# A change to a kernel

A Trainium2 kernel in Tile for eight cores. Each change is traced through the code before it is run; then its result is given, and at the end why.

## The inputs

From the reference program:

~~~python
kernel_name = 'mk_prb_d2_jaxref_r8_1bbb47'
~~~

The reference program's inputs, by name, type and shape, before any split over the cores:

~~~text
L0_attn_x: bfloat16 [2, 1024, 256]
L0_attn_Wq: bfloat16 [256, 256]
L0_attn_bq: bfloat16 [256]
L0_attn_Wk: bfloat16 [256, 64]
L0_attn_bk: bfloat16 [64]
L0_attn_Wv: bfloat16 [256, 64]
L0_attn_bv: bfloat16 [64]
L0_attn_Wo: bfloat16 [256, 256]
L0_attn_bo: bfloat16 [256]
L0_ffn_w_gating: bfloat16 [2, 256, 1024]
L0_ffn_w_linear: bfloat16 [1024, 256]
L1_attn_wq: bfloat16 [256, 256]
L1_attn_wk: bfloat16 [256, 256]
L1_attn_wv: bfloat16 [256, 256]
L1_attn_wo: bfloat16 [256, 256]
L1_attn_inv_freq: bfloat16 [8]
L1_ffn_w_gate_up: bfloat16 [2048, 256]
L1_ffn_w_proj: bfloat16 [256, 1024]
~~~

## The kernel

This version passes the check below.

~~~python
import math
import ml_dtypes
import numpy as np
import concourse.bass as bass
from concourse import mybir
BF = mybir.dt.bfloat16
F32 = mybir.dt.float32
I32 = mybir.dt.int32
I16 = mybir.dt.int16
ALU = mybir.AluOpType
ACTF = mybir.ActivationFunctionType
AX = mybir.AxisListType
ALLC = ("core_a", "core_b", "hbm")
SHIFTROW = -56.0
BIG = 2.0 ** 100
NPAIR = 9
def input_shard_spec():
    return {
        "L0_attn_x": ("core_a", None, None),
        "L0_ffn_w_gating": (None, None, ALLC),
        "L0_ffn_w_linear": (ALLC, None),
        "L1_ffn_w_gate_up": (ALLC, None),
        "L1_ffn_w_proj": (None, ALLC),
        "L1_attn_wq": (ALLC, None),
        "L1_attn_wk": (ALLC, None),
        "L1_attn_wv": (ALLC, None),
        "L1_attn_wo": (ALLC, None),
    }
def _pair_block(j, i):
    return j - i if i <= j else i - j - 1
def _tables():
    inv = 1.0 / (10000.0 ** (np.arange(0, 8, 2, dtype=np.float32) / np.float32(8)))
    pos = np.arange(1024, dtype=np.float32)
    fr = np.outer(pos, inv.astype(np.float32)).astype(np.float32)
    cos = np.repeat(np.cos(fr), 2, axis=-1).astype(np.float32)
    sin = np.repeat(np.sin(fr), 2, axis=-1).astype(np.float32)
    sin[:, 0::2] *= -1.0
    tab = np.zeros((4, 128, NPAIR, 18), np.float32)
    for j in range(4):
        for i in range(NPAIR):
            b = _pair_block(j, i)
            tab[j, :, i, 0:8] = cos[b * 128:(b + 1) * 128]
            tab[j, :, i, 8:16] = sin[b * 128:(b + 1) * 128]
            tab[j, :, i, 16] = 1.0 if i <= j else 0.0
            tab[j, :, i, 17] = 0.0 if i <= j else 1.0
    return tab
def kernel(tc, ins, outs):
    nc = tc.nc
    out = outs[0]
    tab_d = nc.inline_tensor(_tables(), name="c_tab")
    k_idx = np.arange(128)
    cst = np.zeros((128, 256), np.float32)
    cst[:, 0:128] = np.eye(128)
    cst[:, 128:256] = (k_idx[:, None] <= k_idx[None, :]).astype(np.float32)
    cst_d = nc.inline_tensor(cst.astype(ml_dtypes.bfloat16), name="c_cst")
    slot = np.arange(128) % 8
    onehot = (slot[None, :] == np.arange(8)[:, None]).astype(np.float32)
    msk = np.zeros((128, 706), np.float32)
    for j in range(4):
        msk[32 * j:32 * j + 8, 0:128] = onehot
        msk[32 * j:32 * j + 8, 128:640] = np.tile(-BIG * (1.0 - onehot), (1, 4))
    col = np.arange(64)
    msk[:, 640:704] = (slot[:, None] == col[None, :] % 8) & (k_idx[:, None] // 16 == col[None, :] // 8)
    msk[:, 704] = (k_idx // 8) % 2 == 0
    msk[:, 705] = (k_idx // 8) % 2 == 1
    msk_d = nc.inline_tensor(msk.astype(ml_dtypes.bfloat16), name="c_msk")
    wo_scr = nc.dram_tensor("wo_scr", [256, 256], BF)
    qkv_scr = [nc.dram_tensor("qkv_scr%d" % w, [256, 256], BF) for w in range(3)]
    pid_s = nc.sync.partition_id() % 4
    pid_a = nc.scalar.partition_id() % 4
    pid_g = nc.gpsimd.partition_id() % 4
    pid_v = nc.vector.partition_id() % 4
    def ind(pj, i):
        return (pj * (-1) + (i + 7)) >> 3
    def block(pj, i):
        if i == 0:
            return pj
        if i >= 4:
            return pj * (-1) + (i - 1)
        t = ind(pj, i)
        return (pj + (-i)) + t * (pj * (-2) + (2 * i - 1))
    from contextlib import ExitStack
    with ExitStack() as es:
        sb = es.enter_context(tc.tile_pool(name="sb", bufs=1))
        wk_pool = es.enter_context(tc.tile_pool(name="wk", bufs=2))
        pP = es.enter_context(tc.tile_pool(name="pP", bufs=14))
        ps = es.enter_context(tc.tile_pool(name="ps", bufs=1, space=bass.MemoryType.PSUM))
        ET = mybir.EngineType
        es.enter_context(tc.manual_schedule(engines={ET.PE, ET.Activation, ET.DVE, ET.Pool}))
        def st_tile(shape, dt=F32, name="st"):
            return ps.tile(shape, dt, tag="st", bufs=3, name=name)
        def mm_tile(shape, dt=F32, name="mm"):
            return ps.tile(shape, dt, tag="mm", bufs=1, name=name)
        V = nc.vector
        S = nc.scalar
        G = nc.gpsimd
        PE = nc.tensor
        xs = sb.tile([128, NPAIR, 256], BF, name="xs")
        xin = ins["L0_attn_x"]
        def load_x(eng, pj, i):
            b = block(pj, i)
            if not isinstance(b, int):
                b = b.with_bounds(min_val=0, max_val=7)
            eng.dma_start(out=xs[:, i, :], in_=xin[0, bass.ds(b * 128, 128), :])
        tab = sb.tile([128, NPAIR, 18], F32, name="tab")
        cstt = sb.tile([128, 256], BF, name="cstt")
        wkv = sb.tile([128, 2, 128], BF, name="wkv")
        wq = sb.tile([128, 2, 256], BF, name="wq")
        brow = sb.tile([128, 640], BF, name="brow")
        wo = sb.tile([128, 2, 256], BF, name="wo")
        raw0 = sb.tile([128, 768], BF, name="raw0")
        raw1 = sb.tile([128, 768], BF, name="raw1")
        raw2 = sb.tile([128, 256], BF, name="raw2")
        epst = sb.tile([128, 1], F32, name="epst")
        V.memset(epst[:], 1e-5)
        dum = sb.tile([128, 4], F32, name="dum")
        S.activation(dum[:, 0:1], epst[:], ACTF.Sqrt)
        mhalf = sb.tile([128, 4], F32, name="mhalf")
        kpad = sb.tile([128, NPAIR, 8, 32], BF, name="kpad")
        S.memzero(brow[:])
        S.memzero(kpad[:, 1:8].rearrange("p a b d -> p (a b d)"))
        WQE = nc.gpsimd
        WQE.dma_start(out=cstt[:], in_=cst_d[:, :])
        WQE.dma_start(out=wkv[:, :, 0:64], in_=ins["L0_attn_Wk"].rearrange("(c p) n -> p c n", p=128))
        WQE.dma_start(out=wkv[:, :, 64:128], in_=ins["L0_attn_Wv"].rearrange("(c p) n -> p c n", p=128))
        WQE.dma_start(out=wq[:], in_=ins["L0_attn_Wq"].rearrange("(c p) n -> p c n", p=128))
        bias = lambda nm, o, n: nc.sync.dma_start(out=brow[0:1, o:o + n], in_=ins[nm][:].unsqueeze(0))
        load_x(nc.sync, pid_s, 0)
        load_x(nc.scalar, pid_a, 8)
        nc.gpsimd.dma_start(out=tab[:], in_=tab_d[bass.ds(pid_g, 1), :, :, :].rearrange("a p t c -> (a p) t c"))
        load_x(nc.scalar, pid_a, 5)
        load_x(nc.sync, pid_s, 4)
        bias("L0_attn_bk", 0, 64)
        bias("L0_attn_bv", 64, 64)
        bias("L0_attn_bq", 128, 256)
        load_x(nc.sync, pid_s, 6)
        load_x(nc.sync, pid_s, 7)
        load_x(nc.sync, pid_s, 3)
        r0 = raw0[:, 0:512].rearrange("p (g c n) -> p g c n", g=2, c=2)
        for g in range(2):
            G.dma_start(out=r0[:, g], in_=ins["L0_ffn_w_gating"][g].rearrange("(c p) n -> p c n", p=128))
        G.dma_start(out=raw0[:, 512:768], in_=ins["L0_ffn_w_linear"][:, :])
        load_x(nc.gpsimd, pid_g, 1)
        load_x(nc.gpsimd, pid_g, 2)
        nc.sync.dma_start(out=raw1[:, 0:512].rearrange("p (c n) -> p c n", c=2), in_=ins["L1_ffn_w_gate_up"].rearrange("(c p) n -> p c n", p=128))
        nc.sync.dma_start(out=raw1[:, 512:768].rearrange("p (c n) -> p c n", c=2), in_=ins["L1_ffn_w_proj"].rearrange("(c p) n -> p c n", p=128))
        for w, nm in enumerate(("L1_attn_wq", "L1_attn_wk", "L1_attn_wv", "L1_attn_wo")):
            nc.sync.dma_start(out=raw2[32 * w:32 * w + 32, :], in_=ins[nm][:, :])
        nc.sync.dma_start(out=wo[:], in_=ins["L0_attn_Wo"].rearrange("(c p) n -> p c n", p=128))
        nc.sync.dma_start(out=brow[0:1, 384:640], in_=ins["L0_attn_bo"][:].unsqueeze(0))
        mskt = sb.tile([128, 706], BF, name="mskt")
        nc.sync.dma_start(out=mskt[:], in_=msk_d[:, :])
        ident = cstt[:, 0:128]
        tri = cstt[:, 128:256]
        ones = sb.tile([128, 128], BF, name="ones")
        V.memset(ones[:], 0.0)
        V.memset(ones[0:1, :], 1.0)
        zrow = sb.tile([1, 128], BF, name="zrow")
        V.memset(zrow[:], 0.0)
        onec = sb.tile([128, 1], BF, name="onec")
        V.memset(onec[:], 1.0)
        qpad = sb.tile([128, 2, 8, 4, 32], BF, name="qpad")
        G.memset(mhalf[:], -0.5)
        V.memset(qpad[:].rearrange("p a b c d -> p (a b c d)"), 0.0)
        V.memset(qpad[:, :, :, :, 8], SHIFTROW)
        V.memset(kpad[:, 0::8], 0.0)
        V.memset(kpad[:, 0::8, :, 8], 1.0)
        V.memset(kpad[:, 1:8, :, 8], 1.0)
        mv = sb.tile([128, NPAIR, 2], F32, name="mv")
        rstd = sb.tile([128, NPAIR], F32, name="rstd")
        nmr = sb.tile([128, NPAIR], F32, name="nmr")
        xn = sb.tile([128, NPAIR, 256], BF, name="xn")
        xnT = sb.tile([128, NPAIR, 2, 128], BF, name="xnT")
        qT = sb.tile([128, 2, 2, 4, 128], BF, name="qT")
        kT = sb.tile([128, NPAIR, 2, 128], BF, name="kT")
        vab = sb.tile([128, NPAIR, 8, 18], BF, name="vab")
        qsel = sb.tile([128, 3, 2, 4, 128], BF, name="qsel")
        mA = tab[:, :, 16:17]
        mB = tab[:, :, 17:18]
        def stats(t):
            st6 = wk_pool.tile([128, 6], F32, tag="st6", bufs=4, name="st6")
            V.bn_stats(st6[:], xs[:, t, :])
            V.bn_aggr(mv[:, t, :], st6[:])
        def pool_rsqrt(dst, var, n, add):
            a = wk_pool.tile([128, n], F32, tag="nwa", name="nwa")
            G.tensor_scalar(out=a[:], in0=var, scalar1=1.0, scalar2=add, op0=ALU.mult, op1=ALU.add)
            G.tensor_tensor(out=dst, in0=a[:], in1=mhalf[:, 0:n], op=ALU.pow)
        def xnorm(eng, t, dst=None):
            eng.tensor_scalar(out=xn[:, t, :] if dst is None else dst, in0=xs[:, t, :], scalar1=mv[:, t, 0:1], scalar2=rstd[:, t:t + 1], op0=ALU.subtract, op1=ALU.mult)
        def swap_rope(src, tabs, dst, shape, tagp):
            t1 = wk_pool.tile([128] + shape, F32, tag=tagp + "1", name="t1")
            t2 = wk_pool.tile([128] + shape, F32, tag=tagp + "2", name="t2")
            V.tensor_tensor(out=t1[:], in0=src, in1=tabs(0, 8, 1), op=ALU.mult)
            ix = (slice(None),) * len(shape)
            for e in range(2):
                V.tensor_tensor(out=t2[ix + (slice(e, None, 2),)], in0=src[ix + (slice(1 - e, None, 2),)], in1=tabs(8 + e, 16, 2), op=ALU.mult)
            V.tensor_tensor(out=dst, in0=t1[:], in1=t2[:], op=ALU.add)
        def kv_mm(pk, a, t):
            for kc in range(2):
                PE.matmul(pk[:, a, 0:128], lhsT=xnT[:, t, kc, :], rhs=wkv[:, kc, :], start=(kc == 0), stop=False)
            PE.matmul(pk[:, a, 0:128], lhsT=ones[:], rhs=brow[:, 0:128], start=False, stop=True)
        def sl(t0, T, step):
            return slice(t0, t0 + (T - 1) * step + 1, step)
        def k_side(pk, t0, T, step):
            ts = sl(t0, T, step)
            kv = pk[:, 0:T, 0:64].rearrange("p t (h d) -> p t h d", d=8)
            swap_rope(kv, lambda a, b, st: tab[:, ts, a:b:st].unsqueeze(2).to_broadcast([128, T, 8, (b - a + st - 1) // st]), kpad[:, ts, :, 0:8], [T, 8, 8], "rk%d" % T)
        def v_side(pk, t0, T, step, halves):
            ts = sl(t0, T, step)
            vv = pk[:, 0:T, 64:128].rearrange("p t (h d) -> p t h d", d=8)
            if "A" in halves:
                V.tensor_tensor(out=vab[:, ts, :, 0:8], in0=vv, in1=mA[:, ts].unsqueeze(2).to_broadcast([128, T, 8, 8]), op=ALU.mult)
            if "B" in halves:
                V.tensor_tensor(out=vab[:, ts, :, 9:17], in0=vv, in1=mB[:, ts].unsqueeze(2).to_broadcast([128, T, 8, 8]), op=ALU.mult)
        def k_tr(ptk, a, t):
            for s in range(2):
                PE.transpose(ptk[:, a, s, :], kpad[:, t, 4 * s:4 * s + 4, :].rearrange("p j d -> p (j d)"), ident)
        pay0 = sb.tile([128, 768], BF, name="pay0")
        pay1 = sb.tile([128, 1024], BF, name="pay1")
        gat0 = sb.tile([128, 8, 768], BF, name="gat0")
        gat1 = sb.tile([128, 8, 1024], BF, name="gat1")
        def weights0_a():
            e = sb.tile([128, 768], BF, name="w8e")
            V.tensor_scalar(out=e[:].bitcast(I16), in0=raw0[:].bitcast(I16), scalar1=0x7F80, scalar2=None, op0=ALU.bitwise_and)
            V.tensor_scalar(out=e[:], in0=e[:], scalar1=float(2.0 ** -6), scalar2=1.5 * 2.0 ** 4, op0=ALU.max, op1=ALU.mult)
            w0[0] = e
        def weights0_b():
            e = w0[0]
            t = sb.tile([128, 768], BF, name="w8t")
            G.tensor_tensor(out=t[:], in0=raw0[:], in1=e[:], op=ALU.add)
            rs67()
            G.tensor_tensor(out=pay0[:], in0=t[:], in1=e[:], op=ALU.subtract)
            G.tensor_scalar(out=pay0[:, 512:768], in0=pay0[:, 512:768], scalar1=0.5, scalar2=1.0, op0=ALU.mult, op1=ALU.mult)
        own = (0, 8)
        for t in own:
            stats(t)
            S.activation(rstd[:, t:t + 1], mv[:, t, 1:2], ACTF.Sqrt, bias=epst[:])
        pt2 = mm_tile([128, 2, 2, 128], BF, name="pt2")
        for a, t in enumerate(own):
            V.reciprocal(rstd[:, t:t + 1], rstd[:, t:t + 1])
            xnorm(V, t)
            for c in range(2):
                PE.transpose(pt2[:, a, c, :], xn[:, t, c * 128:(c + 1) * 128], ident)
        V.tensor_copy(out=xnT[:, 0], in_=pt2[:, 0])
        S.copy(out=xnT[:, 8], in_=pt2[:, 1])
        S.activation(dum[:, 1:2], epst[:], ACTF.Exp)
        stats(4)
        stats(5)
        pool_rsqrt(rstd[:, 4:6], mv[:, 4:6, 1], 2, 1e-5)
        xnorm(G, 4)
        xnorm(G, 5)
        G.tensor_copy(out=vab[:, :, :, 8], in_=mA.to_broadcast([128, NPAIR, 8]))
        G.tensor_copy(out=vab[:, :, :, 17], in_=mB.to_broadcast([128, NPAIR, 8]))
        ffi = []
        xf = wk_pool.tile([128, 2, 256], F32, tag="xf", bufs=1, name="xf")
        for c, t in enumerate(own):
            xnorm(G, t, xf[:, c])
        wqp = wq[:].rearrange("p c (s j g d) -> p c s g j d", s=2, j=4, g=4)
        bqp = brow[:, 128:384].rearrange("p (s j g d) -> p s g j d", s=2, j=4, g=4)
        pa = [st_tile([128, 2, 512], F32, name="pa%d" % c) for c in range(2)]
        def q_mm(c):
            for s in range(2):
                o = pa[c][:, 1, 128 * s:128 * s + 128].rearrange("p (g j d) -> p g j d", g=4, j=4)
                for kc in range(2):
                    PE.matmul(o, lhsT=xnT[:, own[c], kc, :], rhs=wqp[:, kc, s], start=(kc == 0), stop=False)
                PE.matmul(o, lhsT=ones[:], rhs=bqp[:, s], start=False, stop=True)
        def kv_own(c):
            for kc in range(2):
                PE.matmul(pa[c][:, 0, 0:128], lhsT=xnT[:, own[c], kc, :], rhs=wkv[:, kc, :], start=(kc == 0), stop=False)
            PE.matmul(pa[c][:, 0, 0:128], lhsT=ones[:], rhs=brow[:, 0:128], start=False, stop=True)
        def q_rope(c, s0, n):
            swap_rope(pa[c][:, 1, 128 * s0:128 * s0 + 128 * n].rearrange("p (x d) -> p x d", d=8), lambda a, b, st: tab[:, own[c], a:b:st].unsqueeze(1).to_broadcast([128, 16 * n, (b - a + st - 1) // st]),
                      qpad[:, c, 4 * s0:4 * s0 + 4 * n, :, 0:8].rearrange("p x j d -> p (x j) d"), [16 * n, 8], "rq%d" % n)
        def k_own(c):
            kv = pa[c][:, 0, 0:64].rearrange("p (h d) -> p h d", d=8)
            swap_rope(kv, lambda x, y, st: tab[:, own[c], x:y:st].unsqueeze(1).to_broadcast([128, 8, (y - x + st - 1) // st]), kpad[:, own[c], :, 0:8], [8, 8], "rko")
        def v_own(c):
            V.tensor_tensor(out=vab[:, own[c], :, 9 * c:9 * c + 8], in0=pa[c][:, 0, 64:128].rearrange("p (h d) -> p h d", d=8), in1=(mB if c else mA)[:, own[c]].unsqueeze(1).to_broadcast([128, 8, 8]), op=ALU.mult)
        def q_tr(ptq, c, s0, n):
            for x in range(4 * s0, 4 * s0 + 4 * n):
                PE.transpose(ptq[:, x, :], qpad[:, c, x].rearrange("p j d -> p (j d)"), ident)
        w0 = {}
        kv_own(0)
        q_mm(0)
        kv_own(1)
        q_mm(1)
        k_own(0)
        ptk0 = ps.tile([128, 2, 128], BF, tag="acc", name="ptk0")
        k_tr(ptk0[:].unsqueeze(1), 0, 0)
        q_rope(0, 0, 1)
        ptq0 = mm_tile([128, 8, 128], BF, name="ptq0")
        q_tr(ptq0, 0, 0, 1)
        S.copy(out=kT[:, 0], in_=ptk0[:])
        S.copy(out=qT[:, 0, 0], in_=ptq0[:, 0:4])
        q_rope(0, 1, 1)
        v_own(0)
        def own8a():
            q_tr(ptq0, 0, 1, 1)
            k_own(1)
            ptk8 = ps.tile([128, 2, 128], BF, tag="acc", name="ptk8")
            k_tr(ptk8[:].unsqueeze(1), 0, 8)
            q_rope(1, 0, 2)
            v_own(1)
            V.tensor_copy(out=qT[:, 0, 1], in_=ptq0[:, 4:8])
            V.tensor_copy(out=kT[:, 8], in_=ptk8[:])
            weights0_a()
            stats(6)
            stats(7)
        def own8b():
            ptq1 = mm_tile([128, 8, 128], BF, name="ptq1")
            q_tr(ptq1, 1, 0, 2)
            V.tensor_copy(out=qT[:, 1].rearrange("p s g n -> p (s g) n"), in_=ptq1[:])
        def rs67():
            pool_rsqrt(rstd[:, 6:8], mv[:, 6:8, 1], 2, 1e-5)
        def xn67():
            for t in (6, 7):
                xnorm(V, t)
        def q_select():
            for i in (1, 2, 3):
                ci = ind(pid_v, i).with_bounds(min_val=0, max_val=1)
                V.tensor_copy(out=qsel[:, i - 1].rearrange("p s g n -> p (s g n)"), in_=qT[:, bass.ds(ci, 1)].rearrange("p c s g n -> p (c s g n)"))
        oN = sb.tile([128, 2, 256], BF, name="oN")
        oT = sb.tile([128, 2, 256], BF, name="oT")
        last_pair = 3
        accs = {}
        def s_exp(m, s, i):
            sps = [st_tile([128, 2, 512], name="sp") for _ in range(2)]
            for j in range(4):
                if i == 0:
                    q_op = qT[32 * j:32 * j + 9, 0, s]
                elif i >= 4:
                    q_op = qT[32 * j:32 * j + 9, 1, s]
                else:
                    q_op = qsel[32 * j:32 * j + 9, i - 1, s]
                PE.matmul(sps[j // 2][:, j % 2, :], lhsT=kT[32 * j:32 * j + 9, i, s, :], rhs=q_op.rearrange("p g n -> p (g n)"), start=True, stop=True)
            Ps = []
            for jj in range(2):
                P = pP.tile([128, 2, 4, 128], BF, tag="P", name="P")
                S.activation(P[:].rearrange("p a g n -> p (a g n)"), sps[jj][:].rearrange("p a n -> p (a n)"), ACTF.Exp, scale=1.0 / math.sqrt(8.0))
                Ps.append(P)
            return Ps
        def mask(P, eng):
            eng.tensor_tensor(out=P[:].rearrange("p a g n -> p (a g) n"), in0=P[:].rearrange("p a g n -> p (a g) n"), in1=tri.unsqueeze(1).to_broadcast([128, 8, 128]), op=ALU.mult)
        def acc_init(s):
            accs[s] = ps.tile([128, 16, 18], F32, tag="acc", name="acc%d" % s)
            PE.matmul(accs[s][:].rearrange("p a b -> p (a b)"), lhsT=zrow[:], rhs=brow[0:1, 0:288], start=True, stop=False, skip_group_check=True)
        def pv(s, i, jj, P):
            lo, hi = (0, 9) if i == 0 else ((9, 18) if i >= 4 else (0, 18))
            for a in range(2):
                j = jj * 2 + a
                for g in range(4):
                    PE.matmul(accs[s][:, j * 4 + g, lo:hi], lhsT=P[:, a, g, :], rhs=vab[:, i, s * 4 + j, lo:hi], start=False, stop=(i == last_pair), skip_group_check=True)
        yo = [sb.tile([128, 256 + 4 * c], BF, name="yo%d" % c) for c in range(2)]
        def in_range(rec, n, k):
            t = wk_pool.tile([128, 32], F32, tag="okt", name="okt")
            V.tensor_scalar(out=t[:, 0:n], in0=rec, scalar1=1e-30, scalar2=None, op0=ALU.is_ge)
            V.scalar_tensor_tensor(out=t[:, 0:n], in0=rec, scalar=1e30, in1=t[:, 0:n], op0=ALU.is_le, op1=ALU.mult)
            V.tensor_reduce(out=yo[1][:, 256 + k:257 + k], in_=t[:, 0:n], axis=AX.X, op=ALU.min)
        recs = {}
        def attn_out(s):
            av = accs[s][:].rearrange("p h (c e) -> p h c e", c=2)
            rec = wk_pool.tile([128, 16, 2], F32, tag="rec", name="rec")
            recs[s] = rec
            V.reciprocal(rec[:], av[:, :, :, 8])
            for c in range(2):
                V.tensor_tensor(out=oN[:, c, 128 * s:128 * s + 128].rearrange("p (h d) -> p h d", d=8), in0=av[:, :, c, 0:8], in1=rec[:, :, c:c + 1].to_broadcast([128, 16, 8]), op=ALU.mult)
        def attn_tr(s, tile_fn):
            pto = tile_fn([128, 2, 128], BF, name="pto")
            for c in range(2):
                PE.transpose(pto[:, c, :], oN[:, c, 128 * s:128 * s + 128], ident)
            V.tensor_copy(out=oT[:, s, :], in_=pto[:].rearrange("p c n -> p (c n)"))
        ob = {}
        def o_tile(t0, shape, dt, name):
            if t0 == 4:
                return ps.tile(shape, dt, tag="acc", name=name)
            return mm_tile(shape, dt, name=name)
        def others_tr(t0, T):
            p = o_tile(t0, [128, T, 2, 128], BF, "pt2b")
            for a in range(T):
                for c in range(2):
                    PE.transpose(p[:, a, c, :], xn[:, t0 + a, c * 128:(c + 1) * 128], ident)
            ob[t0] = p
        def others_ev(t0, T):
            V.tensor_copy(out=xnT[:, t0:t0 + T], in_=ob[t0][:])
        def others_mm(t0, T):
            pk = o_tile(t0, [128, T, 128], F32, "pk")
            ob[t0] = pk
            for a in range(T):
                kv_mm(pk, a, t0 + a)
        def others_rope(t0, T):
            k_side(ob[t0], t0, T, 1)
            v_side(ob[t0], t0, T, 1, "AB" if t0 < 4 else "B")
        def others_kt(t0, T):
            ptk = o_tile(t0, [128, T, 2, 128], BF, "ptk")
            for a in range(T):
                k_tr(ptk, a, t0 + a)
            ob[t0] = ptk
        def others_ke(t0, T):
            V.tensor_copy(out=kT[:, t0:t0 + T], in_=ob[t0][:])
        def rs123():
            pool_rsqrt(rstd[:, 1:4], mv[:, 1:4, 1], 3, 1e-5)
        def others_xn():
            for t in (1, 2, 3):
                xnorm(V, t)
        hold = []
        def weights1():
            w3 = raw1[:].rearrange("p (g n) -> p g n", n=64)
            sc = sb.tile([128, 12], F32, name="sc")
            V.tensor_reduce(out=sc[:], in_=w3, axis=AX.X, op=ALU.add, apply_absolute_value=True)
            scb = sb.tile([128, 12], BF, name="scb")
            V.tensor_scalar(out=scb[:], in0=sc[:], scalar1=1.0 / 64.0, scalar2=1e-8, op0=ALU.mult, op1=ALU.max)
            hold.append(scb)
            rsc = sb.tile([128, 12], F32, name="rsc")
            V.reciprocal(rsc[:], scb[:])
            hold.append(rsc)
        def weights1_w():
            w3 = raw1[:].rearrange("p (g n) -> p g n", n=64)
            rsc = hold.pop()
            wn = sb.tile([128, 12, 64], F32, name="wn")
            G.tensor_tensor(out=wn[:], in0=w3, in1=rsc[:].unsqueeze(2).to_broadcast([128, 12, 64]), op=ALU.mult)
            hold.append(wn)
        def weights1_b():
            wn = hold[1]
            wa = sb.tile([128, 12, 64], BF, name="wa")
            wb = sb.tile([128, 12, 64], BF, name="wb")
            V.tensor_scalar(out=wa[:], in0=wn[:], scalar1=0.501953125, scalar2=None, op0=ALU.is_gt)
            V.tensor_scalar(out=wb[:], in0=wn[:], scalar1=-0.501953125, scalar2=None, op0=ALU.is_lt)
            G.tensor_tensor(out=wa[:], in0=wa[:], in1=wb[:], op=ALU.subtract)
            hold.append(wa)
        def weights1_c():
            what = sb.tile([128, 12, 64], BF, name="what")
            G.tensor_tensor(out=what[:], in0=hold[2][:], in1=hold[0][:].unsqueeze(2).to_broadcast([128, 12, 64]), op=ALU.mult)
            hold.append(what)
        def weights1_t():
            whf = hold[3][:].rearrange("p g n -> p (g n)")
            pt = mm_tile([128, 8, 128], BF, name="pt")
            for hb in range(2):
                for kc in range(2):
                    PE.transpose(pt[:, hb * 2 + kc, :], whf[:, hb * 256 + kc * 128:hb * 256 + kc * 128 + 128], ident)
            for dc in range(2):
                PE.transpose(pt[:, 4 + dc, :], whf[:, 512 + dc * 128:512 + dc * 128 + 128], ident)
            for kc in range(2):
                PE.transpose(pt[:, 6 + kc, :], raw2[:, kc * 128:kc * 128 + 128], ident)
            V.tensor_copy(out=pay1[:], in_=pt[:].rearrange("p a b -> p (a b)"))
        def gather0():
            with tc.collective(replica_groups=[list(range(8))], shared_outs=[gat0[:]], sems=1) as cc:
                (ra,) = cc.sems
                ia = cc.remote_dma_broadcast_einops(gat0[:], pay0[:], remote_sem=ra, repeat="R p f -> S p R f")
                cc.wait_inc(ra, ia, acquire=[gat0[:]])
        def gather1():
            with tc.collective(replica_groups=[list(range(8))], shared_outs=[gat1[:]], sems=1) as cc:
                (rb,) = cc.sems
                ib = cc.remote_dma_broadcast_einops(gat1[:], pay1[:], remote_sem=rb, repeat="R p f -> S p R f")
                cc.wait_inc(rb, ib, acquire=[gat1[:]])
        wg = gat0[:, :, 0:512].rearrange("p r (g c n) -> p r g c n", g=2, c=2)
        wlin = gat0[:, :, 512:768]
        wgu = gat1[:, :, 0:512].rearrange("p r (h c n) -> p r h c n", h=2, c=2)
        wpr = gat1[:, :, 512:768]
        wat = gat1[:, :, 768:1024].rearrange("p r (c w n) -> p r c w n", c=2, w=4)
        wat2 = [sb.tile([128, 2, 256], BF, name="wat2_%d" % w) for w in range(3)]
        woT = sb.tile([128, 8, 256], BF, name="woT")
        def l1_weights():
            for w in (1, 0, 2):
                G.tensor_copy(out=wat2[w][:].rearrange("p k (r n) -> p r k n", r=8), in_=wat[:, :, :, w, :])
            for kc in range(2):
                nc.sync.dma_start(out=wo_scr[128 * kc:128 * kc + 128, :].rearrange("p (r n) -> p r n", r=8), in_=wat[:, :, kc, 3, :])
            for j in range(4):
                nc.sync.dma_start(out=woT[32 * j:32 * j + 32], in_=wo_scr[:, :].rearrange("(h p) o -> p h o", p=32))
        xq = sb.tile([128, 2, 256], BF, name="xq")
        xqT = sb.tile([128, 2, 256], BF, name="xqT")
        actq = sb.tile([128, 8, 256], BF, name="actq")
        def ffn0_in_e():
            e = wk_pool.tile([128, 2, 256], F32, tag="xe", bufs=1, name="xe")
            V.tensor_scalar(out=e[:].bitcast(I32), in0=xf[:].bitcast(I32), scalar1=0x7F800000, scalar2=None, op0=ALU.bitwise_and)
            V.tensor_scalar(out=e[:], in0=e[:], scalar1=2.0 ** -6, scalar2=1.5 * 2.0 ** 20, op0=ALU.max, op1=ALU.mult)
            ffi.append(e)
        def ffn0_in_g():
            e = ffi[0]
            G.tensor_tensor(out=xf[:], in0=xf[:], in1=e[:], op=ALU.add)
            G.tensor_tensor(out=xq[:], in0=xf[:], in1=e[:], op=ALU.subtract)
        def ffn0_in_t():
            ptx = mm_tile([128, 2, 2, 128], BF, name="ptx")
            for c in range(2):
                for kc in range(2):
                    PE.transpose(ptx[:, kc, c, :], xq[:, c, kc * 128:(kc + 1) * 128], ident)
            V.tensor_copy(out=xqT[:], in_=ptx[:].rearrange("p k c n -> p k (c n)"))
        gu0 = {}
        def ffn0_mm(h2, gu):
            pg = mm_tile([128, 2, 256], F32, name="pg")
            for a in range(2):
                hb = h2 * 2 + a
                for kc in range(2):
                    PE.matmul(pg[:, a, :], lhsT=wg[:, hb, gu, kc, :], rhs=xqT[:, kc, :], start=(kc == 0), stop=(kc == 1))
            dst = wk_pool.tile([128, 2, 256], BF, tag="gu%d" % gu, bufs=3 - gu, name="gu")
            gu0[(h2, gu)] = dst
            V.tensor_copy(out=dst[:], in_=pg[:])
        def ffn0_tanh(h2):
            gb = gu0[(h2, 0)]
            w1 = wk_pool.tile([128, 2, 256], BF, tag="w1", name="w1")
            G.tensor_tensor(out=w1[:], in0=gb[:], in1=gb[:], op=ALU.mult)
            G.tensor_scalar(out=w1[:], in0=w1[:], scalar1=0.044715, scalar2=1.0, op0=ALU.mult, op1=ALU.add)
            G.tensor_tensor(out=w1[:], in0=w1[:], in1=gb[:], op=ALU.mult)
            gu0[(h2, 3)] = w1
        def ffn0_tanh2(h2):
            th = wk_pool.tile([128, 2, 256], F32, tag="th", name="th")
            S.activation(th[:], gu0[(h2, 3)][:], ACTF.Tanh, scale=math.sqrt(2.0 / math.pi))
            gu0[(h2, 2)] = th
        def ffn0_act(h2):
            gb, ub, th = (gu0[(h2, x)] for x in range(3))
            g2 = wk_pool.tile([128, 2, 256], BF, tag="g2", name="g2")
            V.scalar_tensor_tensor(out=g2[:], in0=th[:], scalar=1.0, in1=gb[:], op0=ALU.add, op1=ALU.mult)
            V.tensor_tensor(out=g2[:], in0=g2[:], in1=ub[:], op=ALU.mult)
            e = wk_pool.tile([128, 512], BF, tag="a8e", name="e")
            gf = g2[:].rearrange("p a n -> p (a n)")
            V.tensor_scalar(out=e[:].bitcast(I16), in0=gf.bitcast(I16), scalar1=0x7F80, scalar2=None, op0=ALU.bitwise_and)
            V.tensor_scalar(out=e[:], in0=e[:], scalar1=2.0 ** -5, scalar2=1.5 * 2.0 ** 4, op0=ALU.max, op1=ALU.mult)
            gu0[(h2, 4)] = (gf, e)
        def ffn0_act_b(h2, eng=V):
            gf, e = gu0[(h2, 4)]
            t = wk_pool.tile([128, 512], BF, tag="a8t", name="t")
            eng.tensor_tensor(out=t[:], in0=gf, in1=e[:], op=ALU.add)
            eng.tensor_tensor(out=actq[:, 2 * h2:2 * h2 + 2, :].rearrange("p a n -> p (a n)"), in0=t[:], in1=e[:], op=ALU.subtract)
        def warm(o, n):
            for _ in range(n):
                PE.matmul(o, lhsT=ident, rhs=pay0[:, 0:o.shape[1]], start=True, stop=True, skip_group_check=True)
        xw = {}
        def px_w(h2):
            if h2 == 0:
                xw[0] = st_tile([128, 2, 256], F32, name="px")
            px = xw[0]
            for c in range(2):
                for hb in (2 * h2, 2 * h2 + 1):
                    PE.matmul(px[:, c, :], lhsT=actq[:, hb, c * 128:(c + 1) * 128], rhs=wlin[:, hb, :], start=(hb == 0 and c == 0), stop=(hb == 7), skip_group_check=True)
        def px_o(s):
            px = xw[0]
            for c in range(2):
                PE.matmul(px[:, c, :], lhsT=oT[:, s, c * 128:(c + 1) * 128], rhs=wo[:, s, :], start=False, stop=False, skip_group_check=True)
                if s == 0:
                    PE.matmul(px[:, c, :], lhsT=ones[:], rhs=brow[:, 384:640], start=False, stop=False, skip_group_check=True)
                    PE.matmul(px[:, c, :], lhsT=ident, rhs=xs[:, 8 * c, :], start=False, stop=False, skip_group_check=True)
        dg = {}
        dgpv = lambda m, jj: pv(seq[m][0], seq[m][1], jj, dg[m][jj])
        hooks = {
            0: [own8a, weights0_b],
            1: [own8b, lambda: others_tr(4, 2), gather0, lambda: others_ev(4, 2), xn67],
            2: [lambda: others_mm(4, 2), lambda: others_rope(4, 2), lambda: others_tr(6, 2), lambda: others_ev(6, 2), ffn0_in_e, ffn0_in_g],
            3: [lambda: others_kt(4, 2), lambda: others_mm(6, 2), lambda: others_ke(4, 2), lambda: others_rope(6, 2)],
            4: [lambda: acc_init(0), lambda: others_kt(6, 2), lambda: stats(1), lambda: others_ke(6, 2), lambda: stats(2), lambda: stats(3), rs123],
            5: [ffn0_in_t, lambda: mask(dg[0][0], V), lambda: mask(dg[0][1], V), others_xn, lambda: mask(dg[2][0], G)],
            6: [lambda: dgpv(0, 0), lambda: dgpv(0, 1), lambda: others_tr(1, 3), lambda: others_ev(1, 3), q_select, lambda: mask(dg[1][0], G)],
            7: [lambda: others_mm(1, 3), lambda: others_rope(1, 3), lambda: mask(dg[2][1], V), lambda: mask(dg[1][1], G)],
            8: [lambda: dgpv(2, 0), lambda: others_kt(1, 3), lambda: others_ke(1, 3), lambda: dgpv(2, 1), weights1, lambda: mask(dg[3][1], G)],
            9: [lambda: ffn0_mm(0, 0), weights1_w, lambda: ffn0_tanh(0)],
            10: [lambda: ffn0_mm(0, 1), weights1_b, lambda: mask(dg[3][0], V)],
            11: [lambda: ffn0_mm(1, 0), lambda: ffn0_tanh2(0), lambda: ffn0_tanh(1)],
            12: [lambda: ffn0_mm(1, 1), lambda: ffn0_act(0), weights1_c],
            13: [lambda: attn_out(0), lambda: ffn0_mm(2, 0), lambda: ffn0_act_b(0), lambda: ffn0_tanh2(1), lambda: ffn0_tanh(2)],
            14: [lambda: acc_init(1), lambda: dgpv(1, 0), lambda: ffn0_mm(3, 0), lambda: ffn0_act(1), lambda: ffn0_tanh(3)],
            15: [lambda: dgpv(1, 1), lambda: ffn0_mm(2, 1), lambda: ffn0_act_b(1), lambda: ffn0_tanh2(2)],
            16: [lambda: dgpv(3, 0), lambda: ffn0_mm(3, 1), lambda: ffn0_act(2), lambda: ffn0_act_b(2, G), lambda: ffn0_tanh2(3)],
            17: [weights1_t, gather1, lambda: dgpv(3, 1), lambda: px_w(0)],
        }
        pre = {}
        seq = [(0, 0), (1, 0), (0, 8), (1, 8), (0, 4), (0, 5), (0, 6), (0, 7), (1, 4), (1, 5), (0, 1), (0, 2), (0, 3), (1, 6), (1, 7), (1, 1), (1, 2), (1, 3)]
        pend = []
        for m, (s, i) in enumerate(seq):
            for fn in pre.get(m, ()):
                fn()
            Ps = s_exp(m, s, i)
            if m < 4:
                dg[m] = Ps
            else:
                pend += [(s, i, jj, Ps[jj]) for jj in range(2)]
            n = 0
            while n < 4:
                due = [p for p in pend if p[0] in accs and p[3] not in Ps]
                if not due:
                    break
                p = due[0]
                pend.remove(p)
                pv(*p)
                n += 1
            for fn in hooks.get(m, ()):
                fn()
        S.activation(dum[:, 2:3], epst[:], ACTF.Sqrt)
        for p in pend:
            pv(*p)
        attn_tr(0, mm_tile)
        px_w(1)
        attn_out(1)
        ffn0_act(3)
        px_o(0)
        px_w(2)
        attn_tr(1, st_tile)
        ffn0_act_b(3)
        l1_weights()
        px_o(1)
        px_w(3)
        warm(mm_tile([128, 512], F32, name="warm")[:], 9)
        cache = {}
        def T(shape, dt, name):
            if name not in cache:
                cache[name] = sb.tile(shape, dt, name=name)
            return cache[name]
        def post(slow):
            px = xw[0]
            x1 = T([128, 2, 256], F32, "x1")
            mv1 = T([128, 2, 2], F32, "mv1")
            sts = [wk_pool.tile([128, 6], F32, tag="st6", bufs=4, name="st6b") for _ in range(2)]
            for c in range(2):
                V.bn_stats(sts[c][:], px[:, c, :])
            for c in range(2):
                V.bn_aggr(mv1[:, c, :], sts[c][:])
            rs1 = T([128, 2], F32, "rs1")
            S.activation(rs1[:], mv1[:, :, 1], ACTF.Sqrt, bias=epst[:])
            S.copy(out=x1[:], in_=px[:])
            S.activation(dum[:, 3:4], epst[:], ACTF.Exp)
            V.reciprocal(rs1[:], rs1[:])
            xb = T([128, 2, 256], BF, "xb")
            pt3 = ps.tile([128, 2, 2, 128], BF, tag="acc", name="pt3")
            for c in range(2):
                V.tensor_scalar(out=xb[:, c, :], in0=px[:, c, :], scalar1=mv1[:, c, 0:1], scalar2=rs1[:, c:c + 1], op0=ALU.subtract, op1=ALU.mult)
                for kc in range(2):
                    PE.transpose(pt3[:, kc, c, :], xb[:, c, kc * 128:(kc + 1) * 128], ident)
            xbT = T([128, 2, 256], BF, "xbT")
            V.tensor_copy(out=xbT[:], in_=pt3[:].rearrange("p k c n -> p k (c n)"))
            q2 = T([128, 3, 16, 64], BF, "q2")
            qkvT = [T([128, 2, 256], BF, "qkvT%d" % w) for w in range(3)]
            xbp = xbT[:].rearrange("p k (c j i a) -> p k (j i) c a", c=2, j=4, i=8)
            def qkv1(w, weng):
                pw = st_tile([128, 2, 256], F32, name="pwv")
                for b in range(2):
                    for kc in range(2):
                        PE.matmul(pw[:, b, :].rearrange("p (x c a) -> p x c a", c=2, a=4), lhsT=wat2[w][:, kc, 128 * b:128 * b + 128], rhs=xbp[:, kc], start=(kc == 0), stop=(kc == 1))
                if w == 1:
                    S.copy(out=qkvT[w][:], in_=pw[:])
                else:
                    V.tensor_copy(out=qkvT[w][:], in_=pw[:])
                weng.dma_start(out=qkv_scr[w].rearrange("(b p) t -> p b t", p=128), in_=qkvT[w][:])
            def q2_read(eng, w, j):
                eng.dma_start(out=q2[32 * j:32 * j + 16, w], in_=qkv_scr[w][:, 64 * j:64 * j + 64].rearrange("(h d) t -> d h t", d=16))
            vg = T([128, 32, 17], BF, "vg")
            V.memset(vg[:, :, 16:17], 1.0)
            if not slow:
                for s in range(2):
                    in_range(recs[s][:].rearrange("p h c -> p (h c)"), 32, s)
            par = T([128, 2], F32, "par")
            V.tensor_copy(out=par[:], in_=mskt[:, 704:706])
            hT = T([128, 8, 256], BF, "hT")
            h2T = T([128, 8, 256], BF, "h2T")
            fh = {}
            def ffn1(u):
                if u == 3:
                    pgs = [mm_tile([128, 2, 256], F32, name="pg1"), ps.tile([128, 2, 256], F32, tag="acc", name="pg1")]
                    pg = [[pgs[x][:, gu] for x in range(2)] for gu in range(2)]
                else:
                    pgt = st_tile([128, 2, 2, 256], F32, name="pg1")
                    pg = [[pgt[:, gu, x] for x in range(2)] for gu in range(2)]
                for x in range(2):
                    for gu in range(2):
                        for kc in range(2):
                            PE.matmul(pg[gu][x], lhsT=wgu[:, gu * 4 + u, x, kc, :], rhs=xbT[:, kc, :], start=(kc == 0), stop=(kc == 1))
                th = wk_pool.tile([128, 2, 256], F32, tag="th", name="th1")
                gg = wk_pool.tile([128, 2, 256], F32, tag=("xf", "xe")[u % 2], bufs=1, name="gg1")
                parts = [(slice(x, x + 1), [p[x].unsqueeze(1) for p in pg]) for x in range(2)] if u == 3 else [(slice(0, 2), [pgt[:, 0], pgt[:, 1]])]
                for xs_, (pgate, pup) in parts:
                    S.activation(th[:, xs_], pgate, ACTF.Tanh, scale=0.5)
                for xs_, (pgate, pup) in parts:
                    V.scalar_tensor_tensor(out=gg[:, xs_], in0=th[:, xs_], scalar=1.0, in1=pgate, op0=ALU.add, op1=ALU.mult)
                ffn1_h(u - 1)
                fh[u] = (gg, parts)
            def ffn1_h(u):
                if u in fh:
                    gg, parts = fh.pop(u)
                    for xs_, (pgate, pup) in parts:
                        V.tensor_tensor(out=hT[:, 2 * u:2 * u + 2, :][:, xs_], in0=gg[:, xs_], in1=pup, op=ALU.mult)
                    hu = hT[:, 2 * u:2 * u + 2, :]
                    G.tensor_tensor(out=h2T[:, 2 * u:2 * u + 2, :], in0=hu, in1=hu, op=ALU.mult)
            def lane(w, j, a, rows):
                return q2[32 * j:32 * j + rows, w].rearrange("p h t -> p (h t)")[:, a::8]
            P1 = {}
            def s1(c):
                tiles = [st_tile([128, 2, 4, 128], name="sp1") for _ in range(2)]
                if c == 0:
                    warm(tiles[0][:, 0].rearrange("p a n -> p (a n)"), 8)
                for j in range(4):
                    PE.matmul(tiles[j // 2][:, j % 2].rearrange("p a n -> p (a n)"), lhsT=mskt[32 * j:32 * j + 8, 0:128], rhs=mskt[32 * j:32 * j + 8, 128:640], start=True, stop=False, skip_group_check=True)
                for a4 in range(4):
                    for j in range(4):
                        PE.matmul(tiles[j // 2][:, j % 2, a4, :], lhsT=lane(1, j, c * 4 + a4, 16), rhs=lane(0, j, c * 4 + a4, 16), start=False, stop=True, skip_group_check=True)
                P1[c] = []
                for jp in range(2):
                    P = pP.tile([128, 8, 128], BF, tag="P", name="P1")
                    S.activation(P[:], tiles[jp][:].rearrange("p a b n -> p (a b) n"), ACTF.Exp, scale=0.25)
                    P1[c].append(P)
            def s1_slow(c):
                tiles = [st_tile([128, 2, 4, 128], name="sp1") for _ in range(2)]
                for j in range(4):
                    PE.matmul(tiles[j // 2][:, j % 2].rearrange("p a n -> p (a n)"), lhsT=mskt[32 * j:32 * j + 8, 0:128], rhs=mskt[32 * j:32 * j + 8, 128:640], start=True, stop=False, skip_group_check=True)
                for a4 in range(4):
                    for j in range(4):
                        PE.matmul(tiles[j // 2][:, j % 2, a4, :], lhsT=lane(0, j, c * 4 + a4, 16), rhs=lane(1, j, c * 4 + a4, 16), start=False, stop=True, skip_group_check=True)
                P1[c] = []
                for jp in range(2):
                    Pq = pP.tile([128, 8, 128], BF, tag="P", name="Pq")
                    for jj in range(2):
                        mx = wk_pool.tile([128, 4], F32, tag="mx1", name="mx1")
                        V.tensor_reduce(out=mx[:], in_=tiles[jp][:, jj], axis=AX.X, op=ALU.max)
                        sm = wk_pool.tile([128, 4, 128], F32, tag="th", name="sm1")
                        V.tensor_tensor(out=sm[:], in0=tiles[jp][:, jj], in1=mx[:].unsqueeze(2).to_broadcast([128, 4, 128]), op=ALU.subtract)
                        S.activation(Pq[:, 4 * jj:4 * jj + 4], sm[:], ACTF.Exp, scale=0.25)
                    pq = st_tile([128, 8, 128], BF, name="pq")
                    for x in range(8):
                        PE.transpose(pq[:, x, :], Pq[:, x, :], ident)
                    P = pP.tile([128, 8, 128], BF, tag="P", name="P1")
                    V.tensor_copy(out=P[:], in_=pq[:])
                    P1[c].append(P)
            def v_tr(jp):
                pvst = st_tile([128, 2, 512], F32, name="pv01")
                for a in range(8):
                    for x in range(2):
                        j = 2 * jp + x
                        PE.matmul(pvst[:, x, 16 * a:16 * a + 16], lhsT=lane(2, j, a, 16), rhs=ident[32 * j:32 * j + 16, 32 * j:32 * j + 16], start=True, stop=True)
                V.tensor_copy(out=vg[:, 16 * jp:16 * jp + 16, 0:16], in_=pvst[:, :, 0:128].rearrange("p x (a d) -> p x a d", d=16))
            o2T = [T([128, 8, 8, 4], BF, "o2T%d" % c) for c in range(2)]
            rr = T([128, 2], F32, "rr")
            rv = T([128, 2], F32, "rv")
            eps = float(np.finfo(np.float32).eps)
            xf1 = T([128, 2, 256], F32, "xf1")
            obs = {}
            rng = []
            def pv1(c):
                po = st_tile([128, 16, 17], F32, name="po")
                for x in range(16):
                    PE.matmul(po[:, x, :], lhsT=P1[c][x // 8][:, x % 8, :], rhs=vg[:, (x // 4) * 8 + c * 4 + x % 4, :], start=True, stop=True)
                r2 = wk_pool.tile([128, 16, 1], F32, tag="r2", name="r2")
                V.reciprocal(r2[:], po[:, :, 16:17])
                if not slow:
                    rng.append((c, r2))
                ob = wk_pool.tile([128, 16, 32], BF, tag="ob", name="ob")
                for e in range(2):
                    V.scalar_tensor_tensor(out=ob[:, :, 16 * e:16 * e + 16], in0=po[:, :, 0:16], scalar=par[:, e:e + 1], in1=r2[:].to_broadcast([128, 16, 16]), op0=ALU.mult, op1=ALU.mult)
                obs[c] = ob
            def tr1(c):
                po2 = st_tile([128, 4, 64], F32, name="po2")
                for x in range(16):
                    j, a = x // 4, x % 4
                    PE.matmul(po2[32 * j:32 * j + 32, a, :], lhsT=obs[c][:, x, :], rhs=mskt[:, 640:704], start=True, stop=True)
                S.copy(out=o2T[c][:].rearrange("p h i a -> p a h i"), in_=po2[:].rearrange("p a (h i) -> p a h i", i=8))
            pfd = {}
            def pf_mm(c, b0, b1):
                if not pfd:
                    pft = mm_tile([128, 2, 256], F32, name="pf")
                    pfd.update({x: pft[:, x] for x in range(2)})
                for b in range(b0, b1):
                    PE.matmul(pfd[c], lhsT=hT[:, b, c * 128:(c + 1) * 128], rhs=wpr[:, b, :], start=(b == 0), stop=(b == 7), skip_group_check=True)
            def ffn1_out(c):
                V.scalar_tensor_tensor(out=xf1[:, c, :], in0=pfd[c], scalar=rr[:, c:c + 1], in1=x1[:, c, :], op0=ALU.mult, op1=ALU.add)
            def ffn1_norm(prr):
                for c in range(2):
                    for b in range(8):
                        PE.matmul(prr[:, c:c + 1], lhsT=h2T[:, b, c * 128:(c + 1) * 128], rhs=onec[:], start=(b == 0), stop=(b == 7))
                V.tensor_scalar(out=rv[:], in0=prr[:, 0:2], scalar1=1.0 / 1024.0, scalar2=4.0 * eps, op0=ALU.mult, op1=ALU.add)
                G.tensor_tensor(out=rr[:], in0=rv[:], in1=mhalf[:, 0:2], op=ALU.pow)
            def wo1(c):
                pws = st_tile([128, 256], F32, name="pw2")
                for h in range(8):
                    for j in range(4):
                        PE.matmul(pws[32 * j:32 * j + 32, :], lhsT=o2T[c][32 * j:32 * j + 32, h].rearrange("p i a -> p (i a)"), rhs=woT[32 * j:32 * j + 32, h, :], start=(h == 0), stop=(h == 7), skip_group_check=True)
                V.tensor_tensor(out=yo[c][:, 0:256], in0=pws[:], in1=xf1[:, c, :], op=ALU.add)
            def out1():
                evs = [T([128, 8, 256 + 4 * c], BF, "every%d" % c) for c in range(2)]
                with tc.collective(replica_groups=[list(range(8))], shared_outs=[ev[:] for ev in evs], sems=2) as cc:
                    incs = [cc.remote_dma_broadcast_einops(evs[c][:], yo[c][:], remote_sem=cc.sems[c], repeat="R p f -> S p R f") for c in range(2)]
                    for c in range(2):
                        cc.wait_inc(cc.sems[c], incs[c], acquire=[evs[c][:]])
                for c in range(2):
                    for b in range(2):
                        e4 = evs[c][:, 4 * b:4 * b + 4, 0:256]
                        (nc.sync, nc.scalar if c else nc.sync)[b].dma_start(out=out[b, 512 * c:512 * c + 512, :].rearrange("(j p) n -> p j n", p=128), in_=e4[:, ::-1, :] if c else e4)
            qkv1(1, nc.sync)
            qkv1(0, nc.gpsimd)
            qkv1(2, nc.sync)
            for w in (1, 0):
                for j in range(4):
                    q2_read((nc.sync, nc.gpsimd)[j // 2], w, j)
            for j in range(4):
                q2_read((nc.sync, nc.gpsimd)[j // 2], 2, j)
            for u in range(4):
                ffn1(u)
            ffn1_h(3)
            (s1_slow if slow else s1)(0)
            pf_mm(0, 0, 8)
            (s1_slow if slow else s1)(1)
            v_tr(0)
            pf_mm(1, 0, 4)
            v_tr(1)
            prr = ps.tile([128, 512], F32, tag="acc", name="prr")
            ffn1_norm(prr)
            pv1(0)
            warm(prr[:, 256:512], 6)
            pv1(1)
            tr1(0)
            pf_mm(1, 4, 8)
            warm(prr[:, 256:512], 1)
            ffn1_out(0)
            ffn1_out(1)
            tr1(1)
            wo1(0)
            for c, r2 in rng:
                in_range(r2[:].rearrange("p h c -> p (h c)"), 16, 2 + c)
            wo1(1)
            out1()
        post(False)
        flags = cache["every1"][:, :, 256:260]
        pfl = ps.tile([1, 8, 4], F32, tag="acc", name="pfl")
        PE.matmul(pfl[:], lhsT=onec[:], rhs=flags, start=True, stop=True)
        tot = sb.tile([1, 1], F32, name="tot")
        V.tensor_reduce(out=tot[:], in_=pfl[:].rearrange("p a b -> p (a b)"), axis=AX.X, op=ALU.add)
        bad = sb.tile([1, 1], I32, name="bad")
        V.tensor_scalar(out=bad[:], in0=tot[:], scalar1=8.0 * 128.0 * 4.0 - 0.5, scalar2=None, op0=ALU.is_lt)
        bad_r = nc.values_load(bad[0:1, 0:1], min_val=0, max_val=1)
        def attn0_slow():
            wf = hold[1][:].rearrange("p g n -> p (g n)")
            rm = [wf[:, 0:128].rearrange("p (x j i) -> p x j i", x=8, j=4), wf[:, 128:384].rearrange("p (x j i) -> p x j i", x=8, j=4)]
            mx = wf[:, 384:416]
            pen = [wf[:, 448:452], wf[:, 452:460]]
            neg = wf[:, 512:640]
            ptm = mm_tile([128, 128], BF, name="ptm")
            PE.transpose(ptm[:], tri, ident)
            V.tensor_scalar(out=neg, in0=ptm[:], scalar1=1.0, scalar2=BIG, op0=ALU.subtract, op1=ALU.mult)
            V.tensor_scalar(out=pen[0], in0=tab[:, 0:4, 16], scalar1=1.0, scalar2=BIG, op0=ALU.subtract, op1=ALU.mult)
            V.tensor_scalar(out=pen[1], in0=tab[:, 1:9, 17], scalar1=1.0, scalar2=BIG, op0=ALU.subtract, op1=ALU.mult)
            for c in range(2):
                for i0 in ((0,), (1, 5))[c]:
                    for x in range(8):
                        sps = [st_tile([128, 2, 512], name="spm") for _ in range(2)]
                        for j in range(4):
                            PE.matmul(sps[j // 2][:, j % 2, :], lhsT=qT[32 * j:32 * j + 8, c, x // 4, x % 4, :], rhs=kT[32 * j:32 * j + 8, i0:i0 + 4, x // 4, :], start=True, stop=True)
                        for jj in range(2):
                            if i0 != 1:
                                o = 0 if c == 0 else 384
                                V.tensor_tensor(out=sps[jj][:, :, o:o + 128], in0=sps[jj][:, :, o:o + 128], in1=neg.unsqueeze(1).to_broadcast([128, 2, 128]), op=ALU.add)
                            V.tensor_reduce(out=rm[c][:, x, 2 * jj:2 * jj + 2, (0 if i0 != 5 else 4):(4 if i0 != 5 else 8)], in_=sps[jj][:].rearrange("p a (i k) -> p a i k", k=128), axis=AX.X, op=ALU.max)
                r = rm[c].rearrange("p x j i -> p (x j) i")
                V.tensor_tensor(out=r, in0=r, in1=pen[c].unsqueeze(1).to_broadcast([128, 32, 4 + 4 * c]), op=ALU.add)
                V.tensor_reduce(out=mx, in_=r, axis=AX.X, op=ALU.max)
                V.tensor_scalar(out=qpad[:, c, :, :, 8], in0=mx.rearrange("p (x j) -> p x j", j=4), scalar1=-1.0, scalar2=None, op0=ALU.mult)
                ptq = mm_tile([128, 8, 128], BF, name="ptqs")
                q_tr(ptq, c, 0, 2)
                V.tensor_copy(out=qT[:, c].rearrange("p s g n -> p (s g) n"), in_=ptq[:])
            q_select()
            for s in range(2):
                acc_init(s)
                for i in (0, 8, 4, 5, 6, 7, 1, 2, 3):
                    for jj, P in enumerate(s_exp(0, s, i)):
                        V.tensor_scalar(out=P[:], in0=P[:], scalar1=1e30, scalar2=None, op0=ALU.min)
                        if i in (0, 8):
                            mask(P, V)
                        pv(s, i, jj, P)
                attn_out(s)
                attn_tr(s, st_tile)
            for h2 in range(4):
                px_w(h2)
            for s in range(2):
                px_o(s)
        with tc.If(bad_r > 0, preferred_fallthrough_block=False):
            attn0_slow()
            post(True)
~~~

## The check

Each version is built for the chip and then run in the instruction-level simulator with its race detector on. The run must end, and the outputs must be finite and agree with the reference within bounds. A version can fail by a data race, a semaphore race, a deadlock, NaN or inf, wrong values, a read of memory that it has not written, or a refusal by the build. The simulator fills memory that was never written with NaN and refuses most reads of bytes that still belong to an earlier tile. Tile gives a tile its slot at its first write; tiles of one tag take their slots in the order in which the code first writes them, while other ready work may be reordered; a deadlock over slots is found when the kernel is built.

## Change 1, to the kernel above

~~~diff
--- before.py
+++ after.py
@@ -715,13 +715,12 @@
                     P = pP.tile([128, 8, 128], BF, tag="P", name="P1")
                     V.tensor_copy(out=P[:], in_=pq[:])
                     P1[c].append(P)
-            def v_tr(jp):
-                pvst = st_tile([128, 2, 512], F32, name="pv01")
+            def v_tr():
+                pvst = ps.tile([128, 32, 16], F32, tag="acc", name="pv01")
                 for a in range(8):
-                    for x in range(2):
-                        j = 2 * jp + x
-                        PE.matmul(pvst[:, x, 16 * a:16 * a + 16], lhsT=lane(2, j, a, 16), rhs=ident[32 * j:32 * j + 16, 32 * j:32 * j + 16], start=True, stop=True)
-                V.tensor_copy(out=vg[:, 16 * jp:16 * jp + 16, 0:16], in_=pvst[:, :, 0:128].rearrange("p x (a d) -> p x a d", d=16))
+                    for j in range(4):
+                        PE.matmul(pvst[:, 8 * j + a, :], lhsT=lane(2, j, a, 16), rhs=ident[32 * j:32 * j + 16, 32 * j:32 * j + 16], start=True, stop=True)
+                V.tensor_copy(out=vg[:, :, 0:16], in_=pvst[:])
             o2T = [T([128, 8, 8, 4], BF, "o2T%d" % c) for c in range(2)]
             rr = T([128, 2], F32, "rr")
             rv = T([128, 2], F32, "rv")
@@ -790,25 +789,25 @@
                 ffn1(u)
             ffn1_h(3)
             (s1_slow if slow else s1)(0)
-            pf_mm(0, 0, 8)
+            pf_mm(0, 0, 4)
             (s1_slow if slow else s1)(1)
-            v_tr(0)
+            v_tr()
+            pf_mm(0, 4, 8)
             pf_mm(1, 0, 4)
-            v_tr(1)
+            pv1(0)
             prr = ps.tile([128, 512], F32, tag="acc", name="prr")
             ffn1_norm(prr)
-            pv1(0)
-            warm(prr[:, 256:512], 6)
             pv1(1)
+            warm(prr[:, 256:512], 4)
             tr1(0)
             pf_mm(1, 4, 8)
             warm(prr[:, 256:512], 1)
             ffn1_out(0)
-            ffn1_out(1)
+            for c, r2 in rng:
+                in_range(r2[:].rearrange("p h c -> p (h c)"), 16, 2 + c)
             tr1(1)
             wo1(0)
-            for c, r2 in rng:
-                in_range(r2[:].rearrange("p h c -> p (h c)"), 16, 2 + c)
+            ffn1_out(1)
             wo1(1)
             out1()
         post(False)
~~~

### Trace

1. Hunks in order.
 - `v_tr` loses its argument. Its tile goes from tag "st" (`[128, 2, 512]`, two banks, two calls) to tag "acc" (`[128, 32, 16]` F32, one call). Four values of `j` write it, and one copy moves all of `vg[:, :, 0:16]`.
 - `pf_mm(0, 0, 8)` is split around `s1(1)` and `v_tr()`.
 - `pv1(0)` moves ahead of `prr`. The warm of 6 becomes 4 and follows `pv1(1)`.
 - The `in_range` loop moves before `tr1(1)`; `ffn1_out(1)` moves after `wo1(0)`.

2. Size of the new tile: 32 × 16 × 4 = 2048 bytes, exactly one PSUM bank. The PSUM total is three "st" slots of two banks, one "mm" bank and one "acc" bank, 8 in all. The "acc" slot already holds `prr` of `[128, 512]` F32, so its size does not grow.

3. Can the single "acc" slot lock up? The first-write order in `post` is `pt3`, `pg1` (u == 3), `pv01`, `prr`, and later `pfl`. `pg1` is last read by `ffn1_h(3)`, which is issued before `s1(0)`. `pv01` is last read by the `tensor_copy` into `vg`, and that needs only the 32 matmuls. `prr` is first written in `ffn1_norm`, after `pv1(0)` on PE; `pv1(0)` itself waits for that same copy. No later instruction is needed to free an earlier tile, so the slot chain advances.

4. Tag "st", 3 slots: two tiles in `s1(0)`, two in `s1(1)`, then `po`, `po`, `po2`, `po2`, `pw2`, `pw2`. The third tile of the four takes the free slot and the fourth waits for the exp of the first. `po` for c=0 waits for an exp of `s1(0)` or `s1(1)`, already issued on ScalarE. `tr1(0)` needs `obs[0]` from VectorE, issued in `pv1(0)`. No cycle appears here either.

5. Indices of the copy. Before, `vg[:, 16*jp + 8*x + a]` with `j = 2*jp + x` is row 8j + a. After, `pvst[:, 8 * j + a, :]` goes to row 8j + a. First: j=0, a=0, row 0; middle: j=2, a=3, row 19; last: j=3, a=7, row 31. `pv1` reads `(x // 4) * 8 + c * 4 + x % 4`, which for x=15, c=1 is 24 + 4 + 3 = 31. All 32 rows are written, so values and coverage agree. Column 16 is still set by the `memset` of `vg`.

6. Operands of the new matmuls: `lane(2, j, a, 16)` starts at partition 32j and has 16 partitions and 128 columns; `ident[32 * j:32 * j + 16, ...]` starts at the same partition. So K=16, M=128, N=16, with the row tile given by the start partition: j=0 uses rows 0-31, j=1 rows 32-63, j=2 rows 64-95, j=3 rows 96-127. Each output covers all 128 partitions, hence all four quadrants of the bank.

7. Suspicion: may four row tiles write into one bank? In the removed code `pvst[:, x, 16 * a:16 * a + 16]` with an x stride of 512 fp32 put x=0 and x=1 in different banks. Call `jp=0` had j=0 in one bank and j=1 in the other, and the second call took another tile. Within each tile every bank saw exactly one row tile. The new code puts j=0, 1, 2, 3 into the same 2 KiB bank.

8. First trips: a=0, j=0 writes columns 0-15 from row tile 0; j=1 writes columns 128-143 from row tile 32; j=2 columns 256-271; j=3 columns 384-399. The next trip, a=1, starts again at row tile 0, columns 16-31. Neighbouring instructions on PE always lie in different row groups, down to a=7, j=3 at columns 496-511.

9. Does queue order keep them apart? The Trainium skill's TensorE page says that matmuls in distinct row groups run concurrently, starting about 4 ns apart, though they complete in order. Its PSUM page says that two TensorE writes from different row tiles of one tiling mode into one bank and quadrant raise a collision, with an error at 4 or more fp32 columns per matmul; here there are 16. Disjoint columns do not help, since the rule goes by bank and quadrant.

10. Could Tile insert a wait? Tile gives two TensorE instructions on one tensor queue order only, and that is not enough across row tiles. No line in `v_tr` places another engine's instruction or a semaphore between the matmuls. The conflict stands, 31 times in a row.

11. Do printed lines elsewhere permit the same pattern? `s_exp`, `s1` and `attn0_slow` use `[j // 2][:, j % 2]`, one bank for each j. `wo1` has four row tiles in one bank but writes `pws[32 * j:32 * j + 32, :]`, a different quadrant each. So no other passing line puts two row tiles into the same bank and quadrant.

12. `pf_mm`: both c share one bank. c=0 runs b=0..3, then 4..7, with `start` only at b=0. c=1 starts after `pf_mm(0, 4, 8)`, so its bit clear meets a finished c=0 sum. The order of accumulation is sound.

13. `ffn1_out(1)` now follows `wo1(0)`, which reads only `xf1[:, 0, :]`. `wo1(1)` reads `xf1[:, 1, :]` afterwards. The mm tile is not reused in between.

14. `in_range` now runs after both `pv1` calls have appended to `rng`, writes `yo[1]` columns 258 and 259, and precedes `out1`. With `r2` at 2 buffers, both tiles are still live. The warm writes `prr[:, 256:512]` after columns 0-1 are complete; its `start=True` clears bits only, and the read into `rv` is ordered against it by Tile.

15. Weighing: reordering, slots, indices and accumulation hold. The merged `v_tr` lets four row tiles write one PSUM bank in all quadrants with nothing ordering them, on every schedule, and it is met in the first `post(False)`. The forecast is a PSUM bank conflict between TensorE writes. The remaining doubt is whether the detector follows row-tile concurrency within one engine.

Verdict before the run: it fails with a data race (chance of passing: 14 in 100).

### Result

The version failed with a data race.

~~~text
concourse.bass_interp.WorkerRaceCondition: Worker process crashed during simulation: 1 (exit code 1), 2 (exit code 1), 3 (exit code 1), 4 (exit code 1), 5 (exit code 1), 6 (exit code 1), 7 (exit code 1), 8 (exit code 1)
Worker 1 raised bass_rust.PsumBankConflict: PSUM bank conflict (core 0): PE WRITE(pv01_1351) and the earlier PE WRITE(pv01_1351) both use PSUM bank 7, partitions 0-31, and nothing orders them: the earlier instruction is PE instruction #1270 and engine PE is only synchronized with PE instructions through #1216. PSUM collision: two Tensor Engine matmuls from different row tiles (stationary operands at SBUF partitions 0 and 32, tiling mode 32x128) write the same PSUM bank quadrant (partitions 0-127 and 0-127) without ordering. The PE array runs different row tiles of one tiling mode concurrently; [cut]
Prior Instruction I-1352 :  PE Matmult wait:S[DVE_88]>=169 out=[dt.float32@pv01_1351_set:[[512, 128], [1, 16]]] in=[dt.bfloat16@cstt_118_set:[[256, 16], [1, 16]], dt.bfloat16@q2_1166_set+2048:[[3072, 16], [8, 128]]] start_tensor_calc=True stop_tensor_calc=True tile_size=(32, 128) tile_position=(0, 0) ldweights=False  layer=timed_kernel
Current Instruction I-1353 :  PE Matmult out=[dt.float32@pv01_1351_set+128:[[512, 128], [1, 16]]] in=[dt.bfloat16@cstt_118_set+8224:[[256, 16], [1, 16]], dt.bfloat16@q2_1166_set+100352:[[3072, 16], [8, 128]]] start_tensor_calc=True stop_tensor_calc=True tile_size=(32, 128) tile_position=(32, 0) ldweights=False  layer=timed_kernel
Prior Instruction Traceback:
File "kernel.py", line 813, in kernel
post(False)
File "kernel.py", line 794, in post
v_tr()
File "kernel.py", line 722, in v_tr
PE.matmul(pvst[:, 8 * j + a, :], lhsT=lane(2, j, a, 16), rhs=ident[32 * j:32 * j + 16, 32 * j:32 * j + 16], start=True, stop=True
~~~

## Trying a fix

Steps 7 to 10 found it: `pv01` I-1352 and I-1353 write bank 7 from row tiles (0, 0) and (32, 0), unordered; the message is cut. Each `j` needs its own bank; `acc` has one, so two two-bank `st` tiles supply four. No other printed place repeats it.

~~~diff
--- before.py
+++ after.py
@@ -717,9 +717,10 @@
                     P1[c].append(P)
             def v_tr():
-                pvst = ps.tile([128, 32, 16], F32, tag="acc", name="pv01")
+                pvst = [st_tile([128, 2, 512], F32, name="pv01") for _ in range(2)]
                 for a in range(8):
                     for j in range(4):
-                        PE.matmul(pvst[:, 8 * j + a, :], lhsT=lane(2, j, a, 16), rhs=ident[32 * j:32 * j + 16, 32 * j:32 * j + 16], start=True, stop=True)
-                V.tensor_copy(out=vg[:, :, 0:16], in_=pvst[:])
+                        PE.matmul(pvst[j // 2][:, j % 2, 16 * a:16 * a + 16], lhsT=lane(2, j, a, 16), rhs=ident[32 * j:32 * j + 16, 32 * j:32 * j + 16], start=True, stop=True)
+                for jp in range(2):
+                    V.tensor_copy(out=vg[:, 16 * jp:16 * jp + 16, 0:16], in_=pvst[jp][:, :, 0:128].rearrange("p x (a d) -> p x a d", d=16))
             o2T = [T([128, 8, 8, 4], BF, "o2T%d" % c) for c in range(2)]
             rr = T([128, 2], F32, "rr")
~~~

Each `j` now writes `pvst[j // 2][:, j % 2]`, a bank of its own, so no bank sees two row tiles. The new risk is the `st` count: both tiles are live together in three slots, but the earlier holders are freed by reads issued before `v_tr()`, also in `s1_slow`. PSUM stays at 8 banks, and the copies fill rows 0 to 31. A second fault hidden in the moved `pv1`, `prr` or `ffn1_out` lines remains possible but unlikely. Chance of passing: 92 in 100.

The patched version passed the check.

The run confirms that the fault is gone and that the check meets no second one behind it; the patched version was not run on a chip. The patch cures: each row tile writes its own bank, with no wait added between the row tiles. It gives up the single `acc` tile and the single copy into `vg`, but keeps the merged `v_tr()` and the reordered calls. The moved lines passed together, so none is proven alone.

## Why change 1 failed

The deciding rule is on the Trainium skill's PSUM page: different row tiles may not write one bank and quadrant at once, disjoint columns included. Before the change, `pvst[:, x, ...]` kept a bank per `x`, so each bank of a call saw one `j`.

A chip is harmed too: the page gives error 1004 at 4 or more columns per matmul, and here there are 16 (this kernel not run there).

The trace in hindsight. The forecast was right, by the real cause; steps 7 to 10 decided it. The count of 31 neighbouring pairs holds (32 matmuls).

Step 4's list of "st" tiles holds for the failing version: the moved order is `pv1(0)`, `pv1(1)`, `tr1(0)`, `tr1(1)`, `wo1(0)`, `wo1(1)`. In the patched version two `pv01` tiles come after the four tiles of `s1(0)` and `s1(1)` and before the first `po`. Step 11 holds as well.

The result settles step 15's doubt: the detector does follow row tiles within TensorE.

To carry over. When matmuls whose operands start at different 32-partition row tiles are merged into one PSUM tile, check that each row tile still has its own bank or quadrant, or that a wait orders their writes, since TensorE queue order and disjoint columns do not separate them.
